# Whole-layer raw kernel: windowed recurrence, MLP and top-2 expert mix, software-pipelined over 49 tiles with hand-placed semaphores and split float32r matmuls

A Trainium2 kernel in raw Bass, reviewed for correctness before it was run.

## The reference

~~~python
import numpy as np
import jax
import jax.numpy as jnp
def _softmax(x, axis=-1):
    return jax.nn.softmax(x, axis=axis)
def _gelu(x):
    return jax.nn.gelu(x, approximate=True)
def _silu(x):
    return jax.nn.silu(x)
def _sigmoid(x):
    return jax.nn.sigmoid(x)
def _layernorm(x, axis=-1, eps=1e-05):
    m = jnp.mean(x, axis=axis, keepdims=True)
    v = jnp.var(x, axis=axis, keepdims=True)
    return (x - m) / jnp.sqrt(v + eps)
def _scatter_add(tgt, idx, src, axis=0):
    return tgt.at[idx].add(src)
def _segment_sum(src, seg, n):
    return jax.ops.segment_sum(src, seg, n)
kernel_name = 'mk_metaformer_d1_conv_nhwc384_r4_dcdbd2'
def setup_inputs(seed: int=0):
    np.random.seed(seed)
    _w = jnp.asarray
    def _rec_inputs():
        import jax
        import jax.numpy as jnp
        _gk = jax.random.key(seed)
        x = -0.000357 + 1 * jax.random.normal(jax.random.fold_in(_gk, 1), (16, 56, 56, 96), jnp.float32)
        return x
    x = _rec_inputs()
    def _L0_conv_setup():
        import jax, jax.numpy as jnp
        import numpy as np
        WS = 7
        EPS = 1e-05
        def _ln(x, w, b):
            mu = jnp.mean(x, axis=-1, keepdims=True)
            var = jnp.mean((x - mu) ** 2, axis=-1, keepdims=True)
            return (x - mu) / jnp.sqrt(var + EPS) * w + b
        def _mamba(xw, A, Bm, Cm):
            xB = xw @ Bm
            xs = jnp.swapaxes(xB, 0, 1)
            def step(h, xb):
                h = xb + h @ A
                return (h, h)
            h0 = jnp.zeros_like(xs[0])
            _, hs = jax.lax.scan(step, h0, xs)
            h = jnp.swapaxes(hs, 0, 1)
            return h @ Cm
        key = jax.random.key(seed)
        ks = jax.random.split(key, 12)
        dim = 96
        hid = 4 * dim
        s = 1.0 / np.sqrt(dim)
        d = {}
        d['x'] = jax.random.normal(ks[0], (16, 56, 56, dim), jnp.float32)
        d['A'] = jax.random.normal(ks[1], (dim, dim), jnp.float32) * (1.0 / dim)
        d['Bm'] = jax.random.normal(ks[2], (dim, dim), jnp.float32) * s
        d['Cm'] = jax.random.normal(ks[3], (dim, dim), jnp.float32) * s
        d['ln1_w'] = jnp.ones((dim,), jnp.float32)
        d['ln1_b'] = jnp.zeros((dim,), jnp.float32)
        d['ln2_w'] = jnp.ones((dim,), jnp.float32)
        d['ln2_b'] = jnp.zeros((dim,), jnp.float32)
        d['W1'] = jax.random.normal(ks[4], (dim, hid), jnp.float32) * s
        d['b1'] = jnp.zeros((hid,), jnp.float32)
        d['W2'] = jax.random.normal(ks[5], (hid, dim), jnp.float32) * (1.0 / np.sqrt(hid))
        d['b2'] = jnp.zeros((dim,), jnp.float32)
        return d
    _L0_conv_all = _L0_conv_setup()
    _L0_conv_in = {k: v for k, v in _L0_conv_all.items() if k in ('A', 'Bm', 'Cm', 'ln1_w', 'ln1_b', 'ln2_w', 'ln2_b', 'W1', 'b1', 'W2', 'b2')}
    del _L0_conv_all
    def _L0_ffn_setup():
        import jax, jax.numpy as jnp
        import numpy as np
        NUM_EXPERTS = 4
        TOP_K = 2
        DIM = 96
        HID = 4 * DIM
        key = jax.random.key(seed)
        ks = jax.random.split(key, 5)
        B, S = (16, 512)
        scale_in = 1.0 / np.sqrt(DIM)
        scale_hid = 1.0 / np.sqrt(HID)
        return {'x': jax.random.normal(ks[0], (B, S, DIM), dtype=jnp.float32), 'gate_w': jax.random.normal(ks[1], (DIM, NUM_EXPERTS), dtype=jnp.float32) * scale_in, 'gate_b': jnp.zeros((NUM_EXPERTS,), dtype=jnp.float32), 'w1': jax.random.normal(ks[2], (NUM_EXPERTS, DIM, HID), dtype=jnp.float32) * scale_in, 'b1': jnp.zeros((NUM_EXPERTS, HID), dtype=jnp.float32), 'w2': jax.random.normal(ks[3], (NUM_EXPERTS, HID, DIM), dtype=jnp.float32) * scale_hid, 'b2': jnp.zeros((NUM_EXPERTS, DIM), dtype=jnp.float32)}
    _L0_ffn_all = _L0_ffn_setup()
    _L0_ffn_in = {k: v for k, v in _L0_ffn_all.items() if k in ('gate_w', 'gate_b', 'w1', 'b1', 'w2', 'b2')}
    del _L0_ffn_all
    return {'x': x, 'L0_conv_A': _L0_conv_in['A'], 'L0_conv_Bm': _L0_conv_in['Bm'], 'L0_conv_Cm': _L0_conv_in['Cm'], 'L0_conv_ln1_w': _L0_conv_in['ln1_w'], 'L0_conv_ln1_b': _L0_conv_in['ln1_b'], 'L0_conv_ln2_w': _L0_conv_in['ln2_w'], 'L0_conv_ln2_b': _L0_conv_in['ln2_b'], 'L0_conv_W1': _L0_conv_in['W1'], 'L0_conv_b1': _L0_conv_in['b1'], 'L0_conv_W2': _L0_conv_in['W2'], 'L0_conv_b2': _L0_conv_in['b2'], 'L0_ffn_gate_w': _L0_ffn_in['gate_w'], 'L0_ffn_gate_b': _L0_ffn_in['gate_b'], 'L0_ffn_w1': _L0_ffn_in['w1'], 'L0_ffn_b1': _L0_ffn_in['b1'], 'L0_ffn_w2': _L0_ffn_in['w2'], 'L0_ffn_b2': _L0_ffn_in['b2']}
def reference(x, L0_conv_A, L0_conv_Bm, L0_conv_Cm, L0_conv_ln1_w, L0_conv_ln1_b, L0_conv_ln2_w, L0_conv_ln2_b, L0_conv_W1, L0_conv_b1, L0_conv_W2, L0_conv_b2, L0_ffn_gate_w, L0_ffn_gate_b, L0_ffn_w1, L0_ffn_b1, L0_ffn_w2, L0_ffn_b2):
    import jax
    import jax.numpy as jnp
    def _L0_conv_ref(x, A, Bm, Cm, ln1_w, ln1_b, ln2_w, ln2_b, W1, b1, W2, b2):
        import jax, jax.numpy as jnp
        import numpy as np
        WS = 7
        EPS = 1e-05
        def _ln(x, w, b):
            mu = jnp.mean(x, axis=-1, keepdims=True)
            var = jnp.mean((x - mu) ** 2, axis=-1, keepdims=True)
            return (x - mu) / jnp.sqrt(var + EPS) * w + b
        def _mamba(xw, A, Bm, Cm):
            xB = xw @ Bm
            xs = jnp.swapaxes(xB, 0, 1)
            def step(h, xb):
                h = xb + h @ A
                return (h, h)
            h0 = jnp.zeros_like(xs[0])
            _, hs = jax.lax.scan(step, h0, xs)
            h = jnp.swapaxes(hs, 0, 1)
            return h @ Cm
        Bn, H, W, C = x.shape
        ws = WS
        w = x.reshape(Bn, H // ws, ws, W // ws, ws, C)
        w = w.transpose(0, 1, 3, 2, 4, 5).reshape(-1, ws * ws, C)
        w = _ln(w, ln1_w, ln1_b)
        w = _mamba(w, A, Bm, Cm)
        xr = w.reshape(Bn, H // ws, W // ws, ws, ws, C)
        xr = xr.transpose(0, 1, 3, 2, 4, 5).reshape(Bn, H, W, C)
        y = _ln(xr, ln2_w, ln2_b)
        y = jax.nn.gelu(y @ W1 + b1, approximate=False) @ W2 + b2
        return xr + y
    def _L0_ffn_ref(x, gate_w, gate_b, w1, b1, w2, b2):
        import jax, jax.numpy as jnp
        import numpy as np
        NUM_EXPERTS = 4
        TOP_K = 2
        DIM = 96
        HID = 4 * DIM
        scores = jnp.einsum('bsd,de->bse', x, gate_w) + gate_b
        probs = jax.nn.softmax(scores, axis=-1)
        topk_vals, topk_idx = jax.lax.top_k(probs, TOP_K)
        mask = jnp.sum(jax.nn.one_hot(topk_idx, NUM_EXPERTS, dtype=probs.dtype), axis=-2)
        masked = probs * mask
        masked = masked / (jnp.sum(masked, axis=-1, keepdims=True) + 1e-09)
        h = jax.nn.gelu(jnp.einsum('bsd,edh->ebsh', x, w1) + b1[:, None, None, :], approximate=False)
        y = jnp.einsum('ebsh,ehd->ebsd', h, w2) + b2[:, None, None, :]
        out = jnp.einsum('bse,ebsd->bsd', masked, y)
        return out
    def _gn(v, G=32, eps=1e-05):
        B_, H_, W_, C_ = v.shape
        g = v.reshape(B_, H_, W_, G, C_ // G)
        m = jnp.mean(g, axis=(1, 2, 4), keepdims=True)
        s = jnp.var(g, axis=(1, 2, 4), keepdims=True)
        return ((g - m) / jnp.sqrt(s + eps)).reshape(v.shape)
    def _ln_c(v, eps=1e-06):
        m = jnp.mean(v, axis=-1, keepdims=True)
        s = jnp.var(v, axis=-1, keepdims=True)
        return (v - m) / jnp.sqrt(s + eps)
    def _ln_t(v, eps=1e-05):
        m = jnp.mean(v, axis=-1, keepdims=True)
        s = jnp.var(v, axis=-1, keepdims=True)
        return (v - m) / jnp.sqrt(s + eps)
    def _to_tokens(v):
        B_, H_, W_, C_ = v.shape
        return v.reshape(B_, H_ * W_, C_)
    def _from_tokens(t, like):
        return t.reshape(like.shape)
    x = x + _L0_conv_ref(_ln_c(x), L0_conv_A, L0_conv_Bm, L0_conv_Cm, L0_conv_ln1_w, L0_conv_ln1_b, L0_conv_ln2_w, L0_conv_ln2_b, L0_conv_W1, L0_conv_b1, L0_conv_W2, L0_conv_b2)
    t = _to_tokens(x)
    t = t + _L0_ffn_ref(_ln_t(t), L0_ffn_gate_w, L0_ffn_gate_b, L0_ffn_w1, L0_ffn_b1, L0_ffn_w2, L0_ffn_b2)
    x = _from_tokens(t, x)
    return x
_drawn_inputs = setup_inputs
def setup_inputs(seed=0):
    import zlib
    import numpy as np
    out = dict(_drawn_inputs(seed))
    spreads = {'L0_conv_ln1_w': (1.0, 0.2),
     'L0_conv_ln1_b': (0.0, 0.1),
     'L0_conv_ln2_w': (1.0, 0.2),
     'L0_conv_ln2_b': (0.0, 0.1),
     'L0_conv_b1': (0.0, 0.1),
     'L0_conv_b2': (0.0, 0.1),
     'L0_ffn_gate_b': (0.0, 0.1),
     'L0_ffn_b1': (0.0, 0.1),
     'L0_ffn_b2': (0.0, 0.1)}
    factors = {}
    for name, (base, spread) in spreads.items():
        noise = np.random.default_rng([zlib.crc32(name.encode()), seed]).standard_normal(out[name].shape)
        drawn = base * np.exp(spread * noise) if base else spread * noise
        out[name] = jnp.asarray(drawn.astype(out[name].dtype))
    for name, factor in factors.items():
        out[name] = (out[name] * factor).astype(out[name].dtype)
    return out
~~~

## The kernel

A first version; none has passed the check yet.

Each tile holds one recurrence step for all 1024 windows, so the 49 steps become 49 tiles, with the state kept as `h_hi`/`h_lo`. A period overlaps the first LayerNorm of tile p+3, the recurrence of p+2, the MLP and gate of p+1, and the four experts of p. Each main matmul operand is split into a rounded float32r part and its remainder, and three products recover near-fp32 accuracy. LayerNorm gains are folded into the weights, and biases other than `b2` and `eb2` enter through two rows of ones.

~~~python
from contextlib import ExitStack
import concourse.bass as bass
from concourse import mybir
F32 = mybir.dt.float32
F32R = mybir.dt.float32r
ALU = mybir.AluOpType
ACT = mybir.ActivationFunctionType
AX_X = mybir.AxisListType.X
P = 128
WIN = 7
TILES = WIN * WIN
SUBS = 8
C = 96
TOK = SUBS * P
BANK = 512
HID = 384
KB = HID // P
EXPERTS = 4
SLOTS = KB * (1 + EXPERTS)
KR = C + 2
EPS_C, EPS_1, EPS_T = 1e-6, 1e-5, 1e-5
COL_B, COL_W1, COL_E = 0, C, C + HID
COL_G = COL_E + EXPERTS * HID
WCOLS = COL_G + 2 * EXPERTS
HI_ON_ACT = (0, 2, 4, 6, 8, 10, 12, 14)
GATE_STEPS = 14
class Period:
    def __init__(self, p, par=None):
        self.number = isinstance(p, int)
        self.p = p
        self.par = p % 2 if par is None else par
        has = lambda t: not self.number or 0 <= t < TILES
        self.final = has(p - 1)
        self.experts = has(p)
        self.mlp = has(p + 1)
        self.recur = has(p + 2)
        self.first_ln = has(p + 3)
    def next(self):
        return Period(self.p + 1, 1 - self.par) if not self.number else Period(self.p + 1)
    def has_unit(self, s):
        return self.mlp if s < KB else self.experts
    def unit(self, s):
        if self.number and self.p < 0:
            return s
        if self.number and self.p == TILES - 1:
            return KB + SLOTS * self.p - KB + s
        return SLOTS * self.p + KB + s
    def up_buf(self, s):
        if self.number and self.p == TILES - 1:
            return self.unit(s) % 2
        return (KB + SLOTS * self.par + s) % 2
    def act_hi(self, s):
        m = sum(x < KB for x in HI_ON_ACT)
        here = sum(x < s for x in HI_ON_ACT)
        if self.number and self.p < 0:
            return here
        if self.number and self.p == TILES - 1:
            return len(HI_ON_ACT) * self.p + here
        return len(HI_ON_ACT) * self.p + m + here
    def group(self, g):
        if self.number and self.p < 0:
            return 0
        if self.number and self.p == TILES - 1:
            return 5 * self.p + g
        return 5 * self.p + 1 + g
    def last_group(self):
        if self.number and self.p == TILES:
            return 5 * (self.p - 1) + EXPERTS
        return 5 * self.p
def periods(eng):
    for p in range(-3, 1):
        yield Period(p)
    with eng.Fori(1, TILES - 5, 2) as p:
        yield Period(p, 1)
        yield Period(p + 1, 0)
    for p in range(TILES - 4, TILES + 1):
        yield Period(p)
def build_program(nc, x, A, Bm, Cm, ln1_w, ln1_b, ln2_w, ln2_b, W1, b1, W2, b2,
                  gate_w, gate_b, ew1, eb1, ew2, eb2, out):
    ctx = ExitStack()
    def sb(name, shape, dt=F32):
        return ctx.enter_context(nc.sbuf_tensor(name, shape, dt))
    def sem(name):
        return ctx.enter_context(nc.semaphore(name))
    with ctx:
        up_ps = ctx.enter_context(nc.psum_tensor("up_ps", [P, 2, TOK], F32))
        y_ps = ctx.enter_context(nc.psum_tensor("y_ps", [P, TOK], F32))
        misc = ctx.enter_context(nc.psum_tensor("misc", [P, TOK], F32))
        misc_tok = misc[:, :].rearrange("p (b n) -> p b n", b=2)[:, :, 0:4 * C]
        w_raw = sb("w_raw", [C, COL_G + EXPERTS])
        w_sc = sb("w_sc", [C, COL_E])
        w_hi = sb("w_hi", [KR, WCOLS], F32R)
        w_lo = sb("w_lo", [C, WCOLS], F32R)
        b_row = sb("b_row", [1, WCOLS])
        b_hi = sb("b_hi", [1, WCOLS], F32R)
        b_lo = sb("b_lo", [1, WCOLS], F32R)
        b1_row = sb("b1_row", [1, HID])
        a_raw = sb("a_raw", [C, 2, C])
        a_hi = sb("a_hi", [C, 2, C], F32R)
        a_lo = sb("a_lo", [C, 2, C], F32R)
        d_raw = sb("d_raw", [P, SLOTS, C])
        d_hi = sb("d_hi", [P, SLOTS, C], F32R)
        d_lo = sb("d_lo", [P, SLOTS, C], F32R)
        b2_col = sb("b2_col", [C, 1 + EXPERTS])
        ln_col = sb("ln_col", [C, 4])
        ident = sb("ident", [P, P])
        neg_half = sb("neg_half", [P, SUBS])
        euler = sb("euler", [P, SUBS * EXPERTS])
        before = sb("before", [P, EXPERTS, EXPERTS])
        x_in = sb("x_in", [P, 2, SUBS, C])
        x_n = sb("x_n", [P, SUBS, C])
        xr = sb("xr", [P, SUBS, C])
        xr_n = sb("xr_n", [P, SUBS, C])
        x_xr = sb("x_xr", [P, SUBS, C])
        acc = sb("acc", [P, 2, SUBS, C])
        acc_n = sb("acc_n", [P, SUBS, C])
        weighted = sb("weighted", [P, SUBS, C])
        out_sb = sb("out_sb", [P, 2, SUBS, C])
        stats = sb("stats", [P, 3, SUBS, 6])
        mean_var = sb("mean_var", [P, 3, SUBS, 2])
        neg_mean = sb("neg_mean", [P, 3, SUBS])
        var_eps = sb("var_eps", [P, 3, SUBS])
        rstd = sb("rstd", [P, 3, SUBS])
        x_hi = sb("x_hi", [KR, TOK], F32R)
        x_lo = sb("x_lo", [C, TOK], F32R)
        h_hi = sb("h_hi", [C, TOK], F32R)
        h_lo = sb("h_lo", [C, TOK], F32R)
        y_hi = sb("y_hi", [KR, TOK], F32R)
        y_lo = sb("y_lo", [C, TOK], F32R)
        t_hi = sb("t_hi", [KR, 2, TOK], F32R)
        t_lo = sb("t_lo", [C, 2, TOK], F32R)
        g = sb("g", [P, 3, TOK])
        g_hi = sb("g_hi", [P, 3, TOK], F32R)
        g_lo = sb("g_lo", [P, 3, TOK], F32R)
        y_sb = sb("y_sb", [C, TOK])
        score = sb("score", [P, SUBS, EXPERTS])
        top = sb("top", [P, SUBS])
        below = sb("below", [P, SUBS, EXPERTS])
        ex = sb("ex", [P, SUBS, EXPERTS])
        more = sb("more", [P, SUBS, EXPERTS, EXPERTS])
        same = sb("same", [P, SUBS, EXPERTS, EXPERTS])
        rank = sb("rank", [P, SUBS, EXPERTS])
        kept = sb("kept", [P, SUBS, EXPERTS])
        sum_all = sb("sum_all", [P, SUBS])
        sum_kept = sb("sum_kept", [P, SUBS])
        denom = sb("denom", [P, SUBS])
        inv = sb("inv", [P, SUBS])
        weight = sb("weight", [P, 2, SUBS, EXPERTS])
        w_loaded = sem("w_loaded")
        bias_rows = sem("bias_rows")
        x_loaded = [sem("x_loaded0"), sem("x_loaded1")]
        stored = [sem("stored0"), sem("stored1")]
        const_step = sem("const_step")
        prep = sem("prep")
        bias_sums = sem("bias_sums")
        up_done, down_done = sem("up_done"), sem("down_done")
        x_turned, xr_turned, acc_turned = sem("x_turned"), sem("xr_turned"), sem("acc_turned")
        h_summed, xr_summed, scored = sem("h_summed"), sem("xr_summed"), sem("scored")
        y_turned = sem("y_turned")
        gelu_done, act_hi_done, y_copied = sem("gelu_done"), sem("act_hi_done"), sem("y_copied")
        x_hi_ok, h_hi_ok, y_hi_ok, t_hi_ok = sem("x_hi_ok"), sem("h_hi_ok"), sem("y_hi_ok"), sem("t_hi_ok")
        xr_copied = sem("xr_copied")
        dve_hi_done, lo_done = sem("dve_hi_done"), sem("lo_done")
        x_lo_ok, h_lo_ok, y_lo_ok, t_lo_ok = sem("x_lo_ok"), sem("h_lo_ok"), sem("y_lo_ok"), sem("t_lo_ok")
        stats_ok = [sem(f"stats_ok{k}") for k in range(3)]
        moments_ok = [sem(f"moments_ok{k}") for k in range(3)]
        x_xr_ok, x2_ok = sem("x_xr_ok"), sem("x2_ok")
        weighted_ok, summed = sem("weighted_ok"), sem("summed")
        gate_step = sem("gate_step")
        ln_step = [sem(f"ln_step{k}") for k in range(3)]
        normed = [sem(f"normed{k}") for k in range(3)]
        ex_ok = sem("ex_ok")
        W_PARTS = 18
        CONSTS = 14
        def nop_value(v):
            return v
        block = ctx.enter_context(nc.Block())
        @block.sync
        def _(sp):
            def load(t, par):
                sp.dma_start(x_in[:, par, :, :].rearrange("p s c -> p (s c)"), x[t, :, :]).then_inc(x_loaded[par], 16)
            def store(t, par):
                sp.wait_ge(summed, EXPERTS * t + EXPERTS)
                sp.dma_start(out[t, :, :], out_sb[:, par, :, :].rearrange("p s c -> p (s c)")).then_inc(stored[par], 16)
            def reload(t, par):
                sp.wait_ge(x_xr_ok, t - 1)
                load(t, par)
            load(0, 0)
            load(1, 1)
            for t in (2, 3, 4):
                reload(t, t % 2)
            with sp.Fori(1, TILES - 5, 2) as p:
                store(p - 1, 0)
                reload(p + 4, 1)
                store(p, 1)
                reload(p + 5, 0)
            for t in range(TILES - 5, TILES):
                store(t, t % 2)
            sp.wait_ge(stored[0], 16 * ((TILES + 1) // 2))
            sp.wait_ge(stored[1], 16 * (TILES // 2))
        @block.gpsimd
        def _(pool):
            pool.memset(ident[:, :], 0.0).then_inc(const_step, 1)
            pool.wait_ge(const_step, 1)
            pool.affine_select(out=ident[:, :], in_=ident[:, :], compare_op=ALU.not_equal, fill=1.0,
                               base=0, pattern=[[-1, P]], channel_multiplier=1).then_inc(const_step, 1)
            pool.memset(neg_half[:, :], -0.5).then_inc(const_step, 1)
            pool.memset(euler[:, :], 2.718281828459045).then_inc(const_step, 1)
            pool.memset(before[:, :, :], 0.0).then_inc(const_step, 1)
            pool.wait_ge(const_step, 5)
            for i in range(1, EXPERTS):
                pool.memset(before[:, i, 0:i], 1.0).then_inc(const_step, 1)
            pool.memset(x_hi[C:KR, :].bitcast(F32), 1.0).then_inc(const_step, 1)
            pool.memset(y_hi[C:KR, :].bitcast(F32), 1.0).then_inc(const_step, 1)
            pool.memset(t_hi[C:KR, 0, :].bitcast(F32), 1.0).then_inc(const_step, 1)
            pool.memset(t_hi[C:KR, 1, :].bitcast(F32), 1.0).then_inc(const_step, 1)
            pool.memset(h_hi[:, :].bitcast(F32), 0.0).then_inc(const_step, 1)
            pool.memset(h_lo[:, :].bitcast(F32), 0.0).then_inc(const_step, 1)
            pool.wait_ge(const_step, CONSTS)
            def normalise(k, t, src, dst, turned, scale, eps):
                pool.wait_ge(moments_ok[k], t + 1)
                pool.tensor_scalar(neg_mean[:, k, :], mean_var[:, k, :, 0], -1.0, None, ALU.mult).then_inc(ln_step[k], 1)
                pool.tensor_scalar(var_eps[:, k, :], mean_var[:, k, :, 1], scale, eps, ALU.mult, ALU.add).then_inc(ln_step[k], 1)
                pool.wait_ge(ln_step[k], 3 * t + 2)
                pool.tensor_tensor(rstd[:, k, :], var_eps[:, k, :], neg_half[:, :], ALU.pow).then_inc(ln_step[k], 1)
                pool.wait_ge(ln_step[k], 3 * t + 3)
                if not (isinstance(t, int) and t == 0):
                    pool.wait_ge(turned, t)
                for s in range(SUBS):
                    ins = pool.tensor_scalar(dst[:, s, :], src[:, s, :], neg_mean[:, k, s:s + 1], rstd[:, k, s:s + 1],
                                             ALU.add, ALU.mult)
                ins.then_inc(normed[k], 1)
            for q in periods(pool):
                if q.mlp:
                    normalise(2, q.p + 1, acc[:, 1 - q.par, :, :], acc_n, acc_turned, 1.0, EPS_T)
                if q.first_ln:
                    normalise(0, q.p + 3, x_in[:, 1 - q.par, :, :], x_n, x_turned, 1.0 + EPS_1, EPS_C * EPS_1)
                if q.recur:
                    normalise(1, q.p + 2, xr[:, :, :], xr_n, xr_turned, 1.0, EPS_1)
                if q.mlp:
                    t = q.p + 1
                    pool.wait_ge(gate_step, GATE_STEPS * t + 3)
                    pool.tensor_tensor(ex[:, :, :].rearrange("p s e -> p (s e)"), euler[:, :],
                                       below[:, :, :].rearrange("p s e -> p (s e)"), ALU.pow).then_inc(ex_ok, 1)
        @block.scalar
        def _(act):
            act.dma_start(w_raw[:, COL_B:COL_W1], Bm[:, :]).then_inc(w_loaded, 16)
            act.dma_start(w_raw[:, COL_W1:COL_E], W1[:, :]).then_inc(w_loaded, 16)
            act.dma_start(w_raw[:, COL_E:COL_G].rearrange("d (e h) -> d e h", e=EXPERTS),
                          ew1.rearrange("e d h -> d e h")).then_inc(w_loaded, 16)
            act.dma_start(w_raw[:, COL_G:COL_G + EXPERTS], gate_w[:, :]).then_inc(w_loaded, 16)
            act.dma_start(a_raw[:, 0, :], A[:, :]).then_inc(w_loaded, 16)
            act.dma_start(a_raw[:, 1, :], Cm[:, :]).then_inc(w_loaded, 16)
            act.dma_start(d_raw[:, 0:KB, :], W2.rearrange("(k p) c -> p k c", p=P)).then_inc(w_loaded, 16)
            for e in range(EXPERTS):
                act.dma_start(d_raw[:, KB * (1 + e):KB * (2 + e), :],
                              ew2[e, :, :].rearrange("(k p) c -> p k c", p=P)).then_inc(w_loaded, 16)
            act.dma_start(b2_col[:, 0:1], b2[:, :]).then_inc(w_loaded, 16)
            act.dma_start(b2_col[:, 1:1 + EXPERTS], eb2[:, :]).then_inc(w_loaded, 16)
            for i, v in enumerate((ln1_w, ln1_b, ln2_w, ln2_b)):
                act.dma_start(ln_col[:, i:i + 1], v[:, :]).then_inc(w_loaded, 16)
            act.dma_start(b1_row[:, :], b1[:, :]).then_inc(w_loaded, 16)
            act.dma_start(b_row[:, COL_E:COL_G], eb1[:, :]).then_inc(w_loaded, 16)
            act.dma_start(b_row[:, COL_G:COL_G + EXPERTS], gate_b[:, :]).then_inc(w_loaded, 16)
            act.wait_ge(prep, W_PARTS)
            act.dma_start(w_hi[C:C + 1, :].bitcast(F32), b_hi[:, :].bitcast(F32)).then_inc(bias_rows, 16)
            act.dma_start(w_hi[C + 1:KR, :].bitcast(F32), b_lo[:, :].bitcast(F32)).then_inc(bias_rows, 16)
            def gelu(q, s):
                n, r, u = q.unit(s), s % 3, q.up_buf(s)
                act.wait_ge(up_done, n + 1)
                if not (q.number and n < 3):
                    act.wait_ge(lo_done, n - 2)
                act.activation(g[:, r, :], up_ps[:, u, :], ACT.Gelu).then_inc(gelu_done, 1)
                if s in HI_ON_ACT:
                    act.wait_ge(gelu_done, n + 1)
                    if not (q.number and n < 3):
                        act.wait_ge(down_done, n - 2)
                    act.copy(g_hi[:, r, :], g[:, r, :]).then_inc(act_hi_done, 1)
            def hi_part(t, made, dst, done):
                act.wait_ge(made, t + 1)
                act.copy(dst, misc[0:C, :]).then_inc(done, 1)
            for q in periods(act):
                for s in range(SLOTS):
                    nx = q.next()
                    if s + 2 < SLOTS:
                        if q.has_unit(s + 2):
                            gelu(q, s + 2)
                    elif q.recur:
                        gelu(nx, s + 2 - SLOTS)
                    if s % KB == KB - 1 and q.has_unit(s):
                        grp = s // KB
                        n = q.group(grp)
                        act.wait_ge(down_done, q.unit(s) + 1)
                        if not (q.number and n == 0):
                            act.wait_ge(y_turned, n)
                        act.activation(y_sb[:, :], y_ps[0:C, :], ACT.Identity,
                                       bias=b2_col[:, grp:grp + 1]).then_inc(y_copied, 1)
                    if s == 1 and q.recur:
                        hi_part(q.p + 2, x_turned, x_hi[0:C, :], x_hi_ok)
                    if s == 4 and q.recur:
                        hi_part(q.p + 2, h_summed, h_hi[:, :], h_hi_ok)
                    if s == 7 and q.recur:
                        act.wait_ge(xr_summed, q.p + 3)
                        act.copy(xr[:, :, :].rearrange("p (b s) c -> p b (s c)", b=2), misc_tok).then_inc(xr_copied, 1)
                    if s == 8 and q.mlp:
                        hi_part(q.p + 1, acc_turned, t_hi[0:C, 1 - q.par, :], t_hi_ok)
                    if s == 11 and q.recur:
                        hi_part(q.p + 2, xr_turned, y_hi[0:C, :], y_hi_ok)
        @block.vector
        def _(dve):
            def f(ap):
                return ap.bitcast(F32)
            done = [0]
            def part(ins):
                done[0] += 1
                ins.then_inc(prep, 1)
            dve.wait_ge(w_loaded, 16 * 20)
            part(dve.tensor_scalar(w_sc[:, COL_B:COL_W1], w_raw[:, COL_B:COL_W1], ln_col[:, 0:1], None, ALU.mult))
            part(dve.tensor_scalar(w_sc[:, COL_W1:COL_E], w_raw[:, COL_W1:COL_E], ln_col[:, 2:3], None, ALU.mult))
            part(dve.memset(b_row[:, COL_G + EXPERTS:WCOLS], 0.0))
            part(dve.memset(f(w_lo[:, COL_G + EXPERTS:WCOLS]), 0.0))
            part(dve.tensor_copy(w_hi[0:C, COL_E:COL_G + EXPERTS], w_raw[:, COL_E:COL_G + EXPERTS]))
            part(dve.tensor_copy(w_lo[:, COL_G:COL_G + EXPERTS], w_raw[:, COL_G:COL_G + EXPERTS]))
            part(dve.tensor_copy(a_hi[:, :, :], a_raw[:, :, :]))
            part(dve.tensor_copy(d_hi[:, :, :], d_raw[:, :, :]))
            dve.wait_ge(prep, 2)
            part(dve.tensor_copy(w_hi[0:C, 0:COL_E], w_sc[:, :]))
            dve.wait_ge(prep, 9)
            part(dve.tensor_tensor(w_lo[:, 0:COL_E], w_sc[:, :], f(w_hi[0:C, 0:COL_E]), ALU.subtract))
            part(dve.tensor_tensor(w_lo[:, COL_E:COL_G], w_raw[:, COL_E:COL_G], f(w_hi[0:C, COL_E:COL_G]), ALU.subtract))
            part(dve.tensor_tensor(w_hi[0:C, COL_G + EXPERTS:WCOLS], w_raw[:, COL_G:COL_G + EXPERTS],
                                   f(w_hi[0:C, COL_G:COL_G + EXPERTS]), ALU.subtract))
            part(dve.tensor_tensor(a_lo[:, :, :], a_raw[:, :, :], f(a_hi[:, :, :]), ALU.subtract))
            part(dve.tensor_tensor(d_lo[:, :, :], d_raw[:, :, :], f(d_hi[:, :, :]), ALU.subtract))
            dve.wait_ge(bias_sums, 1)
            part(dve.tensor_copy(b_row[:, COL_B:COL_W1], misc[0:1, 0:C]))
            part(dve.tensor_tensor(b_row[:, COL_W1:COL_E], misc[0:1, BANK:BANK + HID], b1_row[:, :], ALU.add))
            dve.wait_ge(prep, 16)
            part(dve.tensor_copy(b_hi[:, :], b_row[:, :]))
            dve.wait_ge(prep, 17)
            part(dve.tensor_tensor(b_lo[:, :], b_row[:, :], f(b_hi[:, :]), ALU.subtract))
            assert done[0] == W_PARTS
            dve.wait_ge(const_step, CONSTS)
            def unit_lo(q, s):
                n, r = q.unit(s), s % 3
                if s in HI_ON_ACT:
                    dve.wait_ge(act_hi_done, q.act_hi(s) + 1)
                    dve.tensor_tensor(g_lo[:, r, :], g[:, r, :], f(g_hi[:, r, :]), ALU.subtract).then_inc(lo_done, 1)
                else:
                    dve.wait_ge(gelu_done, n + 1)
                    if not (q.number and n < 3):
                        dve.wait_ge(down_done, n - 2)
                    dve.tensor_copy(g_hi[:, r, :], g[:, r, :]).then_inc(dve_hi_done, 1)
                    dve.wait_ge(dve_hi_done, n - q.act_hi(s) + 1)
                    dve.tensor_tensor(g_lo[:, r, :], g[:, r, :], f(g_hi[:, r, :]), ALU.subtract).then_inc(lo_done, 1)
            def lo_part(t, hi_ok, hi, lo, lo_ok):
                dve.wait_ge(hi_ok, t + 1)
                dve.tensor_tensor(lo, misc[0:C, :], f(hi), ALU.subtract).then_inc(lo_ok, 1)
            def moments(k, t, src):
                for s in range(SUBS):
                    ins = dve.bn_stats(stats[:, k, s, :], src[:, s, :])
                ins.then_inc(stats_ok[k], 1)
                if not (isinstance(t, int) and t == 0):
                    dve.wait_ge(normed[k], t)
                dve.wait_ge(stats_ok[k], t + 1)
                for s in range(SUBS):
                    ins = dve.bn_aggr(mean_var[:, k, s, :], stats[:, k, s, :])
                ins.then_inc(moments_ok[k], 1)
            def tok4(ap):
                return ap.rearrange("p (b s) c -> p b s c", b=2)
            def combine(t, par, e, turned):
                w = weight[:, par, :, e].rearrange("p (b s) -> p b s", b=2).unsqueeze(3).to_broadcast([P, 2, 4, C])
                dve.wait_ge(y_turned, turned + 1)
                dve.tensor_tensor(tok4(weighted[:, :, :]), misc_tok.rearrange("p b (s c) -> p b s c", s=4), w,
                                  ALU.mult).then_inc(weighted_ok, 1)
                dve.wait_ge(weighted_ok, EXPERTS * t + e + 1)
                if e < EXPERTS - 1:
                    dst = acc
                else:
                    dst = out_sb
                    if not (isinstance(t, int) and t < 2):
                        dve.wait_ge(stored[par], 8 * (t - par))
                dve.tensor_tensor(dst[:, par, :, :], acc[:, par, :, :], weighted[:, :, :], ALU.add).then_inc(summed, 1)
            def gate(t, par):
                base, k = GATE_STEPS * t, [0]
                def step(ins):
                    k[0] += 1
                    ins.then_inc(gate_step, 1)
                def after(n):
                    dve.wait_ge(gate_step, base + n)
                by_i = score[:, :, :].unsqueeze(3).to_broadcast([P, SUBS, EXPERTS, EXPERTS])
                by_j = score[:, :, :].unsqueeze(2).to_broadcast([P, SUBS, EXPERTS, EXPERTS])
                row = lambda a: a.unsqueeze(2).to_broadcast([P, SUBS, EXPERTS])
                dve.wait_ge(scored, t + 1)
                step(dve.tensor_reduce(score[:, :, :], misc[:, 0:SUBS * 2 * EXPERTS].rearrange(
                    "p (s l e) -> p s e l", s=SUBS, l=2), AX_X, ALU.add))
                after(1)
                step(dve.tensor_reduce(top[:, :], score[:, :, :], AX_X, ALU.max))
                after(2)
                step(dve.tensor_tensor(below[:, :, :], score[:, :, :], row(top[:, :]), ALU.subtract))
                step(dve.tensor_tensor(more[:, :, :, :], by_j, by_i, ALU.is_gt))
                step(dve.tensor_tensor(same[:, :, :, :], by_j, by_i, ALU.is_equal))
                after(5)
                first = before[:, :, :].unsqueeze(1).to_broadcast([P, SUBS, EXPERTS, EXPERTS])
                step(dve.tensor_tensor(same[:, :, :, :], same[:, :, :, :], first, ALU.mult))
                after(6)
                step(dve.tensor_tensor(more[:, :, :, :], more[:, :, :, :], same[:, :, :, :], ALU.add))
                after(7)
                step(dve.tensor_reduce(rank[:, :, :], more[:, :, :, :], AX_X, ALU.add))
                dve.wait_ge(ex_ok, t + 1)
                step(dve.tensor_reduce(sum_all[:, :], ex[:, :, :], AX_X, ALU.add))
                after(8)
                step(dve.scalar_tensor_tensor(kept[:, :, :], in0=rank[:, :, :], scalar=2.0, in1=ex[:, :, :],
                                              op0=ALU.is_lt, op1=ALU.mult))
                after(10)
                step(dve.tensor_reduce(sum_kept[:, :], kept[:, :, :], AX_X, ALU.add))
                after(11)
                step(dve.scalar_tensor_tensor(denom[:, :], in0=sum_all[:, :], scalar=1e-9, in1=sum_kept[:, :],
                                              op0=ALU.mult, op1=ALU.add))
                after(12)
                step(dve.reciprocal(inv[:, :], denom[:, :]))
                after(13)
                step(dve.tensor_tensor(weight[:, par, :, :], kept[:, :, :], row(inv[:, :]), ALU.mult))
                assert k[0] == GATE_STEPS
            for q in periods(dve):
                te, tm, tp, tl = q.p, q.p + 1, q.p + 2, q.p + 3
                par, npar = q.par, 1 - q.par
                for s in range(SLOTS):
                    nx = q.next()
                    if s + 2 < SLOTS:
                        if q.has_unit(s + 2):
                            unit_lo(q, s + 2)
                    elif q.recur:
                        unit_lo(nx, s + 2 - SLOTS)
                    if s == 0 and q.final:
                        combine(te - 1, npar, EXPERTS - 1, q.last_group())
                    if s == 1 and q.recur:
                        lo_part(tp, x_hi_ok, x_hi[0:C, :], x_lo[:, :], x_lo_ok)
                    if s == 3 and q.mlp:
                        dve.wait_ge(y_turned, q.group(0) + 1)
                        dve.tensor_tensor(acc[:, npar, :, :].rearrange("p (b s) c -> p b (s c)", b=2), misc_tok,
                                          x_xr[:, :, :].rearrange("p (b s) c -> p b (s c)", b=2), ALU.add).then_inc(x2_ok, 1)
                        dve.wait_ge(x2_ok, tm + 1)
                        moments(2, tm, acc[:, npar, :, :])
                    if s == 4 and q.recur:
                        lo_part(tp, h_hi_ok, h_hi[:, :], h_lo[:, :], h_lo_ok)
                    if s == 5 and q.first_ln:
                        dve.wait_ge(x_loaded[npar], 8 * (tl - npar) + 16)
                        moments(0, tl, x_in[:, npar, :, :])
                    if s in (6, 9, 12) and q.experts:
                        combine(te, par, s // KB - 2, q.group(s // KB - 1))
                    if s == 7 and q.recur:
                        dve.wait_ge(xr_copied, tp + 1)
                        dve.tensor_tensor(x_xr[:, :, :], xr[:, :, :], x_in[:, par, :, :], ALU.add).then_inc(x_xr_ok, 1)
                        moments(1, tp, xr[:, :, :])
                    if s == 8 and q.mlp:
                        lo_part(tm, t_hi_ok, t_hi[0:C, npar, :], t_lo[:, npar, :], t_lo_ok)
                    if s == 10 and q.mlp:
                        gate(tm, npar)
                    if s == 11 and q.recur:
                        lo_part(tp, y_hi_ok, y_hi[0:C, :], y_lo[:, :], y_lo_ok)
        @block.tensor
        def _(pe):
            pe.wait_ge(w_loaded, 16 * 20)
            pe.matmul(misc[0:1, 0:C], ln_col[:, 1:2], w_raw[:, COL_B:COL_W1], start=True, stop=True)
            pe.matmul(misc[0:1, BANK:BANK + HID], ln_col[:, 3:4], w_raw[:, COL_W1:COL_E],
                      start=True, stop=True).then_inc(bias_sums, 1)
            pe.wait_ge(const_step, CONSTS)
            pe.wait_ge(prep, W_PARTS)
            pe.wait_ge(bias_rows, 32)
            HALVES = (slice(0, BANK), slice(BANK, TOK))
            def product(dst, rows, terms):
                for i, (w, v) in enumerate(terms):
                    for h in HALVES:
                        ins = pe.matmul(dst[0:rows, h], w, v[:, h], start=(i == 0), stop=(i == len(terms) - 1))
                return ins
            def up(q, s):
                n = q.unit(s)
                if s < KB:
                    hi, lo, col = y_hi[:, :], y_lo[:, :], COL_W1 + P * s
                    if s == 0:
                        pe.wait_ge(y_lo_ok, q.p + 2)
                else:
                    hi, lo, col = t_hi[:, q.par, :], t_lo[:, q.par, :], COL_E + P * (s - KB)
                    if s == KB:
                        pe.wait_ge(t_lo_ok, q.p + 1)
                if not (q.number and n < 2):
                    pe.wait_ge(gelu_done, n - 1)
                c = slice(col, col + P)
                product(up_ps[:, q.up_buf(s), :], P, ((w_hi[:, c], hi), (w_hi[0:C, c], lo),
                                                      (w_lo[:, c], hi[0:C, :]))).then_inc(up_done, 1)
            def down(q, s):
                n, r, grp, k = q.unit(s), s % 3, s // KB, s % KB
                pe.wait_ge(lo_done, n + 1)
                if k == 0 and not (q.number and q.group(grp) == 0):
                    pe.wait_ge(y_copied, q.group(grp))
                terms = ((d_hi[:, s, :], g_hi[:, r, :]), (d_hi[:, s, :], g_lo[:, r, :]), (d_lo[:, s, :], g_hi[:, r, :]))
                for i, (w, v) in enumerate(terms):
                    for h in HALVES:
                        ins = pe.matmul(y_ps[0:C, h], w, v[:, h], start=(k == 0 and i == 0), stop=(k == KB - 1 and i == 2))
                ins.then_inc(down_done, 1)
            freed = [None]
            def use_misc(q, release, value):
                if freed[0] is not None:
                    pe.wait_ge(*freed[0])
                freed[0] = (release, value)
            def to_channels(src):
                for s in range(SUBS):
                    ins = pe.transpose(misc[0:C, s * P:(s + 1) * P], src[:, s, :], ident[:, :])
                return ins
            def turn_y(n):
                pe.wait_ge(y_copied, n + 1)
                for s in range(SUBS):
                    ins = pe.transpose(misc_tok[:, s // 4, (s % 4) * C:(s % 4 + 1) * C],
                                       y_sb[:, s * P:(s + 1) * P], ident[0:C, 0:C])
                ins.then_inc(y_turned, 1)
            first_loop = [True]
            for q in periods(pe):
                te, tm, tp = q.p, q.p + 1, q.p + 2
                par, npar = q.par, 1 - q.par
                if not q.number:
                    freed[0] = (weighted_ok, EXPERTS * (te - 1) + 3)
                if q.number and te == TILES - 4:
                    freed[0] = (weighted_ok, EXPERTS * (te - 1) + 3)
                for s in range(SLOTS):
                    nx = q.next()
                    if s + 2 < SLOTS:
                        if q.has_unit(s + 2):
                            up(q, s + 2)
                    elif q.recur:
                        up(nx, s + 2 - SLOTS)
                    if q.has_unit(s):
                        down(q, s)
                    if s == 0 and q.final:
                        use_misc(q, weighted_ok, EXPERTS * te)
                        turn_y(q.last_group())
                    if s == 1 and q.recur:
                        use_misc(q, x_lo_ok, tp + 1)
                        pe.wait_ge(normed[0], tp + 1)
                        to_channels(x_n).then_inc(x_turned, 1)
                    if s == 3 and q.mlp:
                        use_misc(q, x2_ok, tm + 1)
                        turn_y(q.group(0))
                    if s == 4 and q.recur:
                        use_misc(q, h_lo_ok, tp + 1)
                        pe.wait_ge(x_lo_ok, tp + 1)
                        if not (q.number and tp == 0):
                            pe.wait_ge(h_lo_ok, tp)
                        c = slice(COL_B, COL_W1)
                        product(misc, C, ((w_hi[:, c], x_hi[:, :]), (w_hi[0:C, c], x_lo[:, :]), (w_lo[:, c], x_hi[0:C, :]),
                                          (a_hi[:, 0, :], h_hi[:, :]), (a_hi[:, 0, :], h_lo[:, :]),
                                          (a_lo[:, 0, :], h_hi[:, :]))).then_inc(h_summed, 1)
                    if s in (6, 9, 12) and q.experts:
                        e = s // KB - 2
                        use_misc(q, weighted_ok, EXPERTS * te + e + 1)
                        turn_y(q.group(e + 1))
                    if s == 7 and q.recur:
                        use_misc(q, xr_copied, tp + 1)
                        pe.wait_ge(h_lo_ok, tp + 1)
                        for b in range(SUBS):
                            v = slice(b * P, (b + 1) * P)
                            dst = misc_tok[:, b // 4, (b % 4) * C:(b % 4 + 1) * C]
                            pe.matmul(dst, h_hi[:, v], a_hi[:, 1, :], start=True, stop=False)
                            pe.matmul(dst, h_lo[:, v], a_hi[:, 1, :], start=False, stop=False)
                            ins = pe.matmul(dst, h_hi[:, v], a_lo[:, 1, :], start=False, stop=True)
                        ins.then_inc(xr_summed, 1)
                    if s == 8 and q.mlp:
                        use_misc(q, t_lo_ok, tm + 1)
                        pe.wait_ge(normed[2], tm + 1)
                        to_channels(acc_n).then_inc(acc_turned, 1)
                    if s == 10 and q.mlp:
                        use_misc(q, gate_step, GATE_STEPS * tm + 1)
                        pe.wait_ge(t_lo_ok, tm + 1)
                        c = slice(COL_G, WCOLS)
                        for b in range(SUBS):
                            v = slice(b * P, (b + 1) * P)
                            dst = misc[:, 2 * EXPERTS * b:2 * EXPERTS * (b + 1)]
                            pe.matmul(dst, t_hi[:, npar, v], w_hi[:, c], start=True, stop=False)
                            ins = pe.matmul(dst, t_lo[:, npar, v], w_lo[:, c], start=False, stop=True)
                        ins.then_inc(scored, 1)
                    if s == 11 and q.recur:
                        use_misc(q, y_lo_ok, tp + 1)
                        pe.wait_ge(normed[1], tp + 1)
                        to_channels(xr_n).then_inc(xr_turned, 1)
NAMES = ("x", "L0_conv_A", "L0_conv_Bm", "L0_conv_Cm", "L0_conv_ln1_w", "L0_conv_ln1_b", "L0_conv_ln2_w",
         "L0_conv_ln2_b", "L0_conv_W1", "L0_conv_b1", "L0_conv_W2", "L0_conv_b2", "L0_ffn_gate_w",
         "L0_ffn_gate_b", "L0_ffn_w1", "L0_ffn_b1", "L0_ffn_w2", "L0_ffn_b2")
def kernel(**inputs):
    import numpy as np
    import concourse.bacc as bacc
    from concourse.bass_utils import run_bass_kernel_spmd
    B, H, W, ch = inputs["x"].shape
    a = {n: np.asarray(inputs[n]) for n in NAMES}
    win = a["x"].reshape(B, H // WIN, WIN, W // WIN, WIN, ch).transpose(2, 4, 0, 1, 3, 5)
    a["x"] = win.reshape(TILES, P, SUBS * C)
    for n in ("L0_conv_ln1_w", "L0_conv_ln1_b", "L0_conv_ln2_w", "L0_conv_ln2_b", "L0_conv_b2"):
        a[n] = a[n].reshape(C, 1)
    for n in ("L0_conv_b1", "L0_ffn_gate_b", "L0_ffn_b1"):
        a[n] = a[n].reshape(1, -1)
    a["L0_ffn_b2"] = a["L0_ffn_b2"].T
    nc = bacc.Bacc("TRN2", target_bir_lowering=False, num_devices=1)
    arrays, args = {}, []
    for n in NAMES:
        v = np.ascontiguousarray(a[n])
        arrays[f"in_{n}"] = v
        args.append(nc.dram_tensor(f"in_{n}", v.shape, mybir.dt.from_np(v.dtype), kind="ExternalInput").ap())
    out = nc.dram_tensor("out_0", (TILES, P, SUBS * C), F32, kind="ExternalOutput").ap()
    build_program(nc, *args, out)
    r = run_bass_kernel_spmd(nc, [arrays], core_ids=[0])
    got = np.asarray(r.results[0]["out_0"]).reshape(WIN, WIN, B, H // WIN, W // WIN, ch)
    return np.ascontiguousarray(got.transpose(2, 3, 0, 4, 1, 5)).reshape(B, H, W, ch)
~~~

## The check

The check is the build for the chip, then a run in the instruction-level simulator with its race detector on. The run must end, and the outputs must be finite and agree with the reference within bounds. The ways it can end:

A. it passes
B. a data race: two accesses to the same memory (SBUF, PSUM or DRAM) that nothing orders, a PSUM bank conflict among them
C. a semaphore race: a wait that different increments can meet, or an increment or clear that is not ordered with a wait and can change what the wait sees
D. deadlock or hang: instructions wait on each other for ever, whether the build finds the cycle, the simulator stops, or the run times out
E. NaN or inf turns up in an output or on the way
F. wrong values: finite, but they differ from the reference by more than the check allows
G. a read of memory that was never written or still holds another tile's data, or an access out of bounds
H. the build refuses the kernel: no space, an operand or instruction that the hardware rules do not allow, or a check of the builder such as low-precision accumulation
I. the chip stops the program with an error

## The review, before the run

**Indices over the trips.** Numbered periods are -3..0 and 45..49; `Fori(1, TILES - 5, 2)` covers 1..44.
- `unit` gives 0..2 at p=-1, 3..17 at p=0, 708..722 at p=47 and 723..734 at p=48, without a gap.
- `act_hi` ends at 385 in p=47 and resumes at 8·48+2=386. `group` ends at 240 and resumes at 241; `last_group` gives 240, then 244.
- `up_buf` equals unit parity in every case, and `s % 3` equals unit mod 3.

**misc (two PSUM banks, the busiest buffer).** PE use order is slots 0, 1, 3, 4, 6, 7, 8, 9, 10, 11, 12. `use_misc` waits for the previous use's last reader.
- At the loop head and at p=45, `freed[0] = (weighted_ok, EXPERTS * (te - 1) + 3)` matches the previous slot 12.
- ACT and DVE never read it together: `lo_part` waits `hi_ok`.
- The set-up sums are released by `pe.wait_ge(prep, W_PARTS)`.

**up_ps, y_ps.** `up` waits `gelu_done, n - 1`, so unit n-2 has been read. `down` with k=0 waits `y_copied`. Each half is one bank, so no `start` clears another open group. The xr and gate groups close before the next opens in that bank. All 8 banks are used.

**g, g_hi, g_lo (three slots).** Gelu waits `lo_done, n - 2`. Both g_hi writers wait `down_done, n - 2`, and g_lo inherits that order. The `dve_hi_done` target `n - q.act_hi(s) + 1` counts only DVE units.

**SBUF reuse.**
- x_in: `reload` waits `x_xr_ok, t - 1`. The Pool and DVE reads precede it through `normed[0]`, the transposes and `xr_copied`.
- xr: the next ACT write follows PE's earlier wait on `normed[1]`.
- mean_var: `bn_aggr` waits `normed[k], t`. This also orders Pool's reuse of neg_mean and rstd.
- acc: Pool's read precedes the first expert add through `normed[2]`, `acc_turned` and `t_hi_ok`.
- weight: step 14 has no direct wait. The next odd unit's `dve_hi_done` wait on the same in-order engine covers it.
- out_sb: `8 * (t - par)` is exactly the stores through t-2.

**Counts.** There are 20 weight DMAs (320), 14 constants, 18 prep parts and 14 gate steps. Stores reach 400 and 384. Each compute semaphore has one producing engine. DMAs on `x_loaded` or `stored` do not overlap with the next on the same semaphore.

**Deadlock.** DVE slot 5 needs tile p+3. Its reload waits for x_xr of p+1, from the previous period, after store p-2, whose sum is ready at slot 0 of that period. Pool order (2, 0, 1, ex) follows DVE slots 3, 5, 7, 10. No cycle found.

**Space, shapes, initialisation.** SBUF totals about 194,300 bytes per partition, under the 208 KiB usable figure. The gate tensors have at most three free dimensions. No DVE instruction takes two PSUM inputs. All of w_hi, w_lo, b_row, the ones rows and the initial state are written.

**Numerics.** The double LayerNorm collapses to v(1+EPS_1)+EPS_C·EPS_1, as coded. Tie-breaking through `before` matches top_k. The denominator `1e-9·sum_all + sum_kept` is the reference scaled by the softmax sum. Dropped lo·lo terms are near fp32 rounding. A near-tie in the gate could flip an expert, but that needs a gap around 1e-6.

**Least trusted place.** float32r operands are partly written through float32 views: `pool.memset(h_hi[:, :].bitcast(F32), 0.0)` and the DMAs into `w_hi[C:C + 1, :].bitcast(F32)`. The values are already exact, and the view avoids the cast that the Trainium skill's DMA page restricts to GpSimd queues. A builder rule that float32r matmul inputs have float32r producers might still refuse it. Next are Pool's `ALU.pow` in `tensor_tensor` and the many loop-register wait values. No code line closes these three.

A 0.57, B 0.08, C 0.03, D 0.04, E 0.02, F 0.09, G 0.02, H 0.14, I 0.01.

Forecast: A.

## The result

The version failed with a data race.

~~~text
RaceCondition: Serialization hazard (Pool instruction with Q7 core 6 writing SBUF partitions 96-111 then Pool instruction with Q7 core 0 writing SBUF partitions 96-111): the earlier instruction is Pool instruction #13 and engine Pool is only synchronized with Pool instructions through #10 when the current instruction issues; two Q7 cores both reading, or both writing, the same 16 SBUF partitions at the same time can corrupt data and hang the Pool engine (seen on trn2 hardware). Make the Pool engine wait for the earlier instruction's completion before it issues the current one.
Earlier instruction:
I-132 :  PL Memset out=[dt.float32@before_set+12:[[16, 128], [1, 3]]] mode=Const constant=1065353216  update:S[const_step]++1
Current instruction:
I-133 :  PL Memset out=[dt.float32@x_hi_set+98304:[[1024, 2], [1, 1024]]] mode=Const constant=1065353216  update:S[const_step]++1
~~~

## The repair

A later version passed the same check. Against the failing version:

~~~diff
--- before.py
+++ after.py
@@ -23,7 +23,10 @@
 COL_G = COL_E + EXPERTS * HID
 WCOLS = COL_G + 2 * EXPERTS
 HI_ON_ACT = (0, 2, 4, 6, 8, 10, 12, 14)
+HI_ON_DVE = tuple(s for s in range(SLOTS) if s not in HI_ON_ACT)
 GATE_STEPS = 14
+LN_STEPS = 4
+MOMENT_STEPS = 3
 class Period:
     def __init__(self, p, par=None):
         self.number = isinstance(p, int)
@@ -49,14 +52,13 @@
         if self.number and self.p == TILES - 1:
             return self.unit(s) % 2
         return (KB + SLOTS * self.par + s) % 2
-    def act_hi(self, s):
-        m = sum(x < KB for x in HI_ON_ACT)
-        here = sum(x < s for x in HI_ON_ACT)
+    def before(self, s, slots):
+        mlp, here = sum(x < KB for x in slots), sum(x < s for x in slots)
         if self.number and self.p < 0:
             return here
         if self.number and self.p == TILES - 1:
-            return len(HI_ON_ACT) * self.p + here
-        return len(HI_ON_ACT) * self.p + m + here
+            return len(slots) * self.p + here
+        return len(slots) * self.p + mlp + here
     def group(self, g):
         if self.number and self.p < 0:
             return 0
@@ -117,7 +119,9 @@
         weighted = sb("weighted", [P, SUBS, C])
         out_sb = sb("out_sb", [P, 2, SUBS, C])
         stats = sb("stats", [P, 3, SUBS, 6])
-        mean_var = sb("mean_var", [P, 3, SUBS, 2])
+        apart = sb("apart", [P, 3, SUBS])
+        mean2 = sb("mean2", [P, 3, SUBS])
+        sq_dev = sb("sq_dev", [P, 3, SUBS])
         neg_mean = sb("neg_mean", [P, 3, SUBS])
         var_eps = sb("var_eps", [P, 3, SUBS])
         rstd = sb("rstd", [P, 3, SUBS])
@@ -152,6 +156,7 @@
         stored = [sem("stored0"), sem("stored1")]
         const_step = sem("const_step")
         prep = sem("prep")
+        rows_set = sem("rows_set")
         bias_sums = sem("bias_sums")
         up_done, down_done = sem("up_done"), sem("down_done")
         x_turned, xr_turned, acc_turned = sem("x_turned"), sem("xr_turned"), sem("acc_turned")
@@ -171,9 +176,7 @@
         normed = [sem(f"normed{k}") for k in range(3)]
         ex_ok = sem("ex_ok")
         W_PARTS = 18
-        CONSTS = 14
-        def nop_value(v):
-            return v
+        CONSTS = 8
         block = ctx.enter_context(nc.Block())
         @block.sync
         def _(sp):
@@ -210,26 +213,20 @@
             pool.wait_ge(const_step, 5)
             for i in range(1, EXPERTS):
                 pool.memset(before[:, i, 0:i], 1.0).then_inc(const_step, 1)
-            pool.memset(x_hi[C:KR, :].bitcast(F32), 1.0).then_inc(const_step, 1)
-            pool.memset(y_hi[C:KR, :].bitcast(F32), 1.0).then_inc(const_step, 1)
-            pool.memset(t_hi[C:KR, 0, :].bitcast(F32), 1.0).then_inc(const_step, 1)
-            pool.memset(t_hi[C:KR, 1, :].bitcast(F32), 1.0).then_inc(const_step, 1)
-            pool.memset(h_hi[:, :].bitcast(F32), 0.0).then_inc(const_step, 1)
-            pool.memset(h_lo[:, :].bitcast(F32), 0.0).then_inc(const_step, 1)
             pool.wait_ge(const_step, CONSTS)
+            def per_token(ap):
+                return ap.unsqueeze(2).to_broadcast([P, SUBS, C])
             def normalise(k, t, src, dst, turned, scale, eps):
                 pool.wait_ge(moments_ok[k], t + 1)
-                pool.tensor_scalar(neg_mean[:, k, :], mean_var[:, k, :, 0], -1.0, None, ALU.mult).then_inc(ln_step[k], 1)
-                pool.tensor_scalar(var_eps[:, k, :], mean_var[:, k, :, 1], scale, eps, ALU.mult, ALU.add).then_inc(ln_step[k], 1)
-                pool.wait_ge(ln_step[k], 3 * t + 2)
+                pool.tensor_tensor(neg_mean[:, k, :], mean2[:, k, :], neg_half[:, :], ALU.mult).then_inc(ln_step[k], 1)
+                pool.tensor_scalar(var_eps[:, k, :], sq_dev[:, k, :], scale / C, eps, ALU.mult, ALU.add).then_inc(ln_step[k], 1)
+                pool.wait_ge(ln_step[k], LN_STEPS * t + 2)
                 pool.tensor_tensor(rstd[:, k, :], var_eps[:, k, :], neg_half[:, :], ALU.pow).then_inc(ln_step[k], 1)
-                pool.wait_ge(ln_step[k], 3 * t + 3)
                 if not (isinstance(t, int) and t == 0):
                     pool.wait_ge(turned, t)
-                for s in range(SUBS):
-                    ins = pool.tensor_scalar(dst[:, s, :], src[:, s, :], neg_mean[:, k, s:s + 1], rstd[:, k, s:s + 1],
-                                             ALU.add, ALU.mult)
-                ins.then_inc(normed[k], 1)
+                pool.tensor_tensor(dst[:, :, :], src, per_token(neg_mean[:, k, :]), ALU.add).then_inc(ln_step[k], 1)
+                pool.wait_ge(ln_step[k], LN_STEPS * t + 4)
+                pool.tensor_tensor(dst[:, :, :], dst[:, :, :], per_token(rstd[:, k, :]), ALU.mult).then_inc(normed[k], 1)
             for q in periods(pool):
                 if q.mlp:
                     normalise(2, q.p + 1, acc[:, 1 - q.par, :, :], acc_n, acc_turned, 1.0, EPS_T)
@@ -310,6 +307,10 @@
         def _(dve):
             def f(ap):
                 return ap.bitcast(F32)
+            for rows in (x_hi[C:KR, :], y_hi[C:KR, :], t_hi[C:KR, 0, :], t_hi[C:KR, 1, :]):
+                dve.memset(f(rows), 1.0).then_inc(rows_set, 1)
+            for state in (h_hi, h_lo):
+                dve.memset(f(state[:, :]), 0.0).then_inc(rows_set, 1)
             done = [0]
             def part(ins):
                 done[0] += 1
@@ -344,14 +345,14 @@
             def unit_lo(q, s):
                 n, r = q.unit(s), s % 3
                 if s in HI_ON_ACT:
-                    dve.wait_ge(act_hi_done, q.act_hi(s) + 1)
+                    dve.wait_ge(act_hi_done, q.before(s, HI_ON_ACT) + 1)
                     dve.tensor_tensor(g_lo[:, r, :], g[:, r, :], f(g_hi[:, r, :]), ALU.subtract).then_inc(lo_done, 1)
                 else:
                     dve.wait_ge(gelu_done, n + 1)
                     if not (q.number and n < 3):
                         dve.wait_ge(down_done, n - 2)
                     dve.tensor_copy(g_hi[:, r, :], g[:, r, :]).then_inc(dve_hi_done, 1)
-                    dve.wait_ge(dve_hi_done, n - q.act_hi(s) + 1)
+                    dve.wait_ge(dve_hi_done, q.before(s, HI_ON_DVE) + 1)
                     dve.tensor_tensor(g_lo[:, r, :], g[:, r, :], f(g_hi[:, r, :]), ALU.subtract).then_inc(lo_done, 1)
             def lo_part(t, hi_ok, hi, lo, lo_ok):
                 dve.wait_ge(hi_ok, t + 1)
@@ -360,16 +361,24 @@
                 for s in range(SUBS):
                     ins = dve.bn_stats(stats[:, k, s, :], src[:, s, :])
                 ins.then_inc(stats_ok[k], 1)
+                dve.wait_ge(stats_ok[k], MOMENT_STEPS * t + 1)
+                mean_e, dev_e, mean_o, dev_o = (stats[:, k, :, i] for i in (1, 2, 4, 5))
+                dve.tensor_tensor(apart[:, k, :], mean_e, mean_o, ALU.subtract).then_inc(stats_ok[k], 1)
                 if not (isinstance(t, int) and t == 0):
                     dve.wait_ge(normed[k], t)
-                dve.wait_ge(stats_ok[k], t + 1)
-                for s in range(SUBS):
-                    ins = dve.bn_aggr(mean_var[:, k, s, :], stats[:, k, s, :])
-                ins.then_inc(moments_ok[k], 1)
+                dve.tensor_tensor(mean2[:, k, :], mean_e, mean_o, ALU.add)
+                dve.wait_ge(stats_ok[k], MOMENT_STEPS * t + 2)
+                dve.scalar_tensor_tensor(apart[:, k, :], in0=apart[:, k, :], scalar=C / 4, in1=apart[:, k, :],
+                                         op0=ALU.mult, op1=ALU.mult)
+                dve.tensor_tensor(sq_dev[:, k, :], dev_e, dev_o, ALU.add).then_inc(stats_ok[k], 1)
+                dve.wait_ge(stats_ok[k], MOMENT_STEPS * t + 3)
+                dve.tensor_tensor(sq_dev[:, k, :], sq_dev[:, k, :], apart[:, k, :], ALU.add).then_inc(moments_ok[k], 1)
             def tok4(ap):
                 return ap.rearrange("p (b s) c -> p b s c", b=2)
             def combine(t, par, e, turned):
                 w = weight[:, par, :, e].rearrange("p (b s) -> p b s", b=2).unsqueeze(3).to_broadcast([P, 2, 4, C])
+                if not (isinstance(t, int) and t == 0 and e == 0):
+                    dve.wait_ge(summed, EXPERTS * t + e)
                 dve.wait_ge(y_turned, turned + 1)
                 dve.tensor_tensor(tok4(weighted[:, :, :]), misc_tok.rearrange("p b (s c) -> p b s c", s=4), w,
                                   ALU.mult).then_inc(weighted_ok, 1)
@@ -468,6 +477,7 @@
             pe.wait_ge(const_step, CONSTS)
             pe.wait_ge(prep, W_PARTS)
             pe.wait_ge(bias_rows, 32)
+            pe.wait_ge(rows_set, 6)
             HALVES = (slice(0, BANK), slice(BANK, TOK))
             def product(dst, rows, terms):
                 for i, (w, v) in enumerate(terms):
@@ -514,7 +524,6 @@
                     ins = pe.transpose(misc_tok[:, s // 4, (s % 4) * C:(s % 4 + 1) * C],
                                        y_sb[:, s * P:(s + 1) * P], ident[0:C, 0:C])
                 ins.then_inc(y_turned, 1)
-            first_loop = [True]
             for q in periods(pe):
                 te, tm, tp = q.p, q.p + 1, q.p + 2
                 par, npar = q.par, 1 - q.par
~~~

## Which parts matter

Each of these was run through the same check:

- the repair without its part at lines 373 to 517 (from `dve.wait_ge(y_turned, turned + 1)`) of the failing version: failed with a data race ("RaceCondition: Single-core race (core 0) / WRITE(weighted) without proper synchronization with prior op READ(weighted) which is DVE instruction #4357, but this WRITE is only synchronized with DVE instructions through #4356. / Prior Instruction I-2537 : DVE TensorTensor wait:S[weighted_ok]>=191 out=[dt.float32@acc_set+768:[[1536, 128], [1, 768]]] in=[dt.float32@acc_set+768:[[1536, 128], [1, 768]], dt.float32@weighted_set:[[768, 128], [1, 768]]] op=AluOpType.add  update:S[summed]++1")

## Why

**The reported fault.** Two neighbouring Pool writes in the constant set-up have no wait between them:

`pool.memset(before[:, i, 0:i], 1.0).then_inc(const_step, 1)` with i=3, then `pool.memset(x_hi[C:KR, :].bitcast(F32), 1.0).then_inc(const_step, 1)`.

The tool prints them as I-132 and I-133. `before_set+12` with three elements per partition is i=3. `x_hi_set+98304` is 96 · 1024, so that write starts at partition 96 and covers two partitions.

The first write covers 128 partitions, and the message gives partitions 96-111 to Q7 core 6. For the second write it gives the same group to core 0. The message fits a mapping in which lanes count from the instruction's start partition. That mapping is an inference from this one message.

The ordering numbers agree. The i=3 memset is the eighth `const_step` increment and is Pool #13, so the fifth increment is Pool #10. The last wait issued is `pool.wait_ge(const_step, 5)`, hence "only synchronized with Pool instructions through #10". The three `before` memsets, #11 to #13, are uncovered. The next wait, for `CONSTS`, comes after all six row and state memsets. No bytes overlap; the conflict is over the 16-partition group.

**What removes it.** The repair deletes those six memsets from Pool, issues them on DVE with `rows_set`, and lowers `CONSTS` to 8. Every remaining Pool instruction covers 128 partitions from partition 0, so one core always serves one group. This cures the conflict and does not merely hide it.

The run without the part at lines 373 to 517 keeps this move and no longer reports the Pool hazard; it stops at a different one. The move was not run alone. A smaller cure for this message, not run, is `pool.wait_ge(const_step, 8)` before the `x_hi` memset.

**A second race.** That same run fails on `weighted`. The prior instruction waits `weighted_ok>=191`, and `EXPERTS * t + e + 1` = 191 gives t=47, e=2: the add at slot 12 of period 47. The next write of `weighted` is the multiply for e=3, at slot 0 of period 48.

In most periods DVE runs `unit_lo(nx, 1)` in between. Slot 1 is a DVE slot, and its `dve_hi_done` wait also covers the earlier add. In period 47 `q.recur` is false, so slots 13 and 14 do nothing. In period 48 `has_unit(2)` is false too.

The `y_turned` wait does not help. PE's `use_misc` waits `weighted_ok` of the multiply, not `summed` of the add.

The added `dve.wait_ge(summed, EXPERTS * t + e)` asks for 4·47+3 = 191 adds, exactly through e=2. The failing version has the same `combine` and the same schedule, so it carries this race behind the first one. A run of the failing version with only the Pool fault cured is not shown.

**Other lines in the removed part.** It also held `pe.wait_ge(rows_set, 6)`. Without that wait the run reported nothing about the rows, although PE reads them long before tile 47. PE's `prep` wait, met by later instructions of the same in-order DVE queue, appears to order those memsets already. Deleting `first_loop` removes an unused name.

**Lines unrelated to both messages.** The `before(s, slots)` helper gives the same wait values as before. The rewritten `moments` and `normalise` touch neither pair of instructions. Whether they cure anything else was not run.

## On a chip

The tool message says two Q7 cores writing the same 16 partitions at the same time can corrupt data and hang the Pool engine, "seen on trn2 hardware", so harm on a chip is possible. The Trainium skill's GPSIMD Engine Reference supports the missing order, since a core starts its next instruction while other cores may still be writing the previous one. Nothing shown says what the `weighted` race would do on a chip.

## The review in hindsight

The review treated the Pool set-up as a count: "There are 20 weight DMAs (320), 14 constants, 18 prep parts and 14 gate steps." That shows consumers wait long enough, but the review says nothing about order among Pool instructions whose bytes differ.

The code shows the risky spot. After `pool.wait_ge(const_step, 5)`, Pool writes go from all 128 partitions to `x_hi[C:KR, :]`, which starts at 96, with no wait between. The skill page warns that consecutive Pool instructions do not hold the cores together. That a write starting at 96 is served by core 0 comes only from the tool message, since the page gives partitions 96-111 to core 6.

The review also never lists `weighted`. For `weight` it relied on "The next odd unit's `dve_hi_done` wait on the same in-order engine covers it." That holds for `weight`, but cover of this kind depends on units being present. Tracing `combine` from slot 12 of period 47 to slot 0 of period 48 finds no unit, because `q.recur` and `has_unit(2)` are false. The `misc` check followed `weighted_ok`, which marks the multiply, and did not ask what orders the add's read of `weighted`.

## What to carry to other kernels

For a scratch buffer reused on one engine, name the wait that covers its last reader, not only its last writer. If that wait belongs to unrelated work, recheck it in the fill and drain periods, where that work may be skipped.
